# Vector-engine one-hot stage reworked to two steps per instruction, with the end-of-super signal and TensorE issue order adjusted

A Trainium2 kernel in raw Bass, reviewed for correctness before it was run.

## The reference

~~~python
import numpy as np
import jax
import jax.numpy as jnp
def _softmax(x, axis=-1):
    return jax.nn.softmax(x, axis=axis)
def _gelu(x):
    return jax.nn.gelu(x, approximate=True)
def _silu(x):
    return jax.nn.silu(x)
def _sigmoid(x):
    return jax.nn.sigmoid(x)
def _layernorm(x, axis=-1, eps=1e-05):
    m = jnp.mean(x, axis=axis, keepdims=True)
    v = jnp.var(x, axis=axis, keepdims=True)
    return (x - m) / jnp.sqrt(v + eps)
def _scatter_add(tgt, idx, src, axis=0):
    return tgt.at[idx].add(src)
def _segment_sum(src, seg, n):
    return jax.ops.segment_sum(src, seg, n)
kernel_name = 'mk_gnn_resnorm_d1_gnn_r8_71a1ea'
def setup_inputs(seed: int=0):
    np.random.seed(seed)
    _w = jnp.asarray
    def _rec_inputs():
        import jax
        import jax.numpy as jnp
        _gk = jax.random.key(seed)
        x = 0.0001712 + 1 * jax.random.normal(jax.random.fold_in(_gk, 1), (12500, 16), jnp.float32)
        src = jax.random.randint(jax.random.fold_in(_gk, 2), (400000,), 0, 12500, jnp.int32)
        dst = jnp.minimum((12500 * jax.random.uniform(jax.random.fold_in(_gk, 3), (400000,)) ** 2.0).astype(jnp.int32), 99999)
        _o = jnp.argsort(dst, stable=True)
        src = src[_o]
        dst = dst[_o]
        edge_attr_13 = 2.91757e-06 + 0.999892 * jax.random.normal(jax.random.fold_in(_gk, 12), (400000, 13), jnp.float32)
        return (x, src, dst, edge_attr_13)
    x, src, dst, edge_attr_13 = _rec_inputs()
    def _L0_gnn_setup():
        import jax, jax.numpy as jnp
        import numpy as np
        N = 6250
        E = 100000
        NC = 16
        FDIM = 13
        HID = 32
        NREPEATS = 2
        def _gru_cell(x, h, w_ih, w_hh, b_ih, b_hh):
            gi = x @ w_ih.T + b_ih
            gh = h @ w_hh.T + b_hh
            i_r, i_z, i_n = jnp.split(gi, 3, axis=1)
            h_r, h_z, h_n = jnp.split(gh, 3, axis=1)
            r = jax.nn.sigmoid(i_r + h_r)
            z = jax.nn.sigmoid(i_z + h_z)
            n = jnp.tanh(i_n + r * h_n)
            return (1.0 - z) * n + z * h
        key = jax.random.key(seed)
        ks = jax.random.split(key, 10)
        hx = jax.random.normal(ks[0], (N, NC), dtype=jnp.float32)
        edgefeats = jax.random.normal(ks[1], (E, FDIM), dtype=jnp.float32)
        edge_src = jax.random.randint(ks[2], (E,), 0, N, dtype=jnp.int32)
        edge_dst = jax.random.randint(ks[3], (E,), 0, N, dtype=jnp.int32)
        fnet_w1 = jax.random.normal(ks[4], (FDIM, HID), dtype=jnp.float32) * (1.0 / np.sqrt(FDIM))
        fnet_b1 = jnp.zeros((HID,), dtype=jnp.float32)
        fnet_w2 = jax.random.normal(ks[5], (HID, NC * NC), dtype=jnp.float32) * (0.1 / np.sqrt(HID))
        fnet_b2 = jnp.zeros((NC * NC,), dtype=jnp.float32)
        gru_w_ih = jax.random.normal(ks[6], (3 * NC, NC), dtype=jnp.float32) * (1.0 / np.sqrt(NC))
        gru_w_hh = jax.random.normal(ks[7], (3 * NC, NC), dtype=jnp.float32) * (1.0 / np.sqrt(NC))
        gru_b_ih = jnp.zeros((3 * NC,), dtype=jnp.float32)
        gru_b_hh = jnp.zeros((3 * NC,), dtype=jnp.float32)
        return {'hx': hx, 'edgefeats': edgefeats, 'edge_src': edge_src, 'edge_dst': edge_dst, 'fnet_w1': fnet_w1, 'fnet_b1': fnet_b1, 'fnet_w2': fnet_w2, 'fnet_b2': fnet_b2, 'gru_w_ih': gru_w_ih, 'gru_w_hh': gru_w_hh, 'gru_b_ih': gru_b_ih, 'gru_b_hh': gru_b_hh}
    _L0_gnn_all = _L0_gnn_setup()
    _L0_gnn_in = {k: v for k, v in _L0_gnn_all.items() if k in ('fnet_w1', 'fnet_b1', 'fnet_w2', 'fnet_b2', 'gru_w_ih', 'gru_w_hh', 'gru_b_ih', 'gru_b_hh')}
    del _L0_gnn_all
    return {'x': x, 'src': src, 'dst': dst, 'edge_attr_13': edge_attr_13, 'L0_gnn_fnet_w1': _L0_gnn_in['fnet_w1'], 'L0_gnn_fnet_b1': _L0_gnn_in['fnet_b1'], 'L0_gnn_fnet_w2': _L0_gnn_in['fnet_w2'], 'L0_gnn_fnet_b2': _L0_gnn_in['fnet_b2'], 'L0_gnn_gru_w_ih': _L0_gnn_in['gru_w_ih'], 'L0_gnn_gru_w_hh': _L0_gnn_in['gru_w_hh'], 'L0_gnn_gru_b_ih': _L0_gnn_in['gru_b_ih'], 'L0_gnn_gru_b_hh': _L0_gnn_in['gru_b_hh']}
def reference(x, src, dst, edge_attr_13, L0_gnn_fnet_w1, L0_gnn_fnet_b1, L0_gnn_fnet_w2, L0_gnn_fnet_b2, L0_gnn_gru_w_ih, L0_gnn_gru_w_hh, L0_gnn_gru_b_ih, L0_gnn_gru_b_hh):
    import jax
    import jax.numpy as jnp
    def _L0_gnn_ref(hx, edgefeats, edge_src, edge_dst, fnet_w1, fnet_b1, fnet_w2, fnet_b2, gru_w_ih, gru_w_hh, gru_b_ih, gru_b_hh):
        import jax, jax.numpy as jnp
        import numpy as np
        N = 6250
        E = 100000
        NC = 16
        FDIM = 13
        HID = 32
        NREPEATS = 2
        def _gru_cell(x, h, w_ih, w_hh, b_ih, b_hh):
            gi = x @ w_ih.T + b_ih
            gh = h @ w_hh.T + b_hh
            i_r, i_z, i_n = jnp.split(gi, 3, axis=1)
            h_r, h_z, h_n = jnp.split(gh, 3, axis=1)
            r = jax.nn.sigmoid(i_r + h_r)
            z = jax.nn.sigmoid(i_z + h_z)
            n = jnp.tanh(i_n + r * h_n)
            return (1.0 - z) * n + z * h
        n_nodes, nc = hx.shape
        w = jax.nn.relu(edgefeats @ fnet_w1 + fnet_b1) @ fnet_w2 + fnet_b2
        W = w.reshape(-1, nc, nc)
        deg = jax.ops.segment_sum(jnp.ones((edge_dst.shape[0],), hx.dtype), edge_dst, num_segments=n_nodes)
        inv_deg = 1.0 / jnp.maximum(deg, 1.0)
        for _ in range(NREPEATS):
            xj = hx[edge_src]
            m = jnp.einsum('ei,eio->eo', xj, W)
            agg = jax.ops.segment_sum(m, edge_dst, num_segments=n_nodes)
            agg = agg * inv_deg[:, None]
            hx = _gru_cell(agg, hx, gru_w_ih, gru_w_hh, gru_b_ih, gru_b_hh)
        return hx
    x = _layernorm(x + _L0_gnn_ref(x, edge_attr_13, src, dst, L0_gnn_fnet_w1, L0_gnn_fnet_b1, L0_gnn_fnet_w2, L0_gnn_fnet_b2, L0_gnn_gru_w_ih, L0_gnn_gru_w_hh, L0_gnn_gru_b_ih, L0_gnn_gru_b_hh), axis=-1)
    return x
_drawn_inputs = setup_inputs
def setup_inputs(seed=0):
    import zlib
    import numpy as np
    out = dict(_drawn_inputs(seed))
    spreads = {'L0_gnn_fnet_b1': (0.0, 2.0),
     'L0_gnn_fnet_b2': (0.0, 0.1),
     'L0_gnn_gru_b_ih': (0.0, 0.1),
     'L0_gnn_gru_b_hh': (0.0, 0.1)}
    factors = {'edge_attr_13': 3.022, 'L0_gnn_fnet_w1': 3.017}
    for name, (base, spread) in spreads.items():
        noise = np.random.default_rng([zlib.crc32(name.encode()), seed]).standard_normal(out[name].shape)
        drawn = base * np.exp(spread * noise) if base else spread * noise
        out[name] = jnp.asarray(drawn.astype(out[name].dtype))
    for name, factor in factors.items():
        out[name] = (out[name] * factor).astype(out[name].dtype)
    return out
~~~

## The kernel before

This version passed the check below.

Parts that the change does not touch are left out, as marked.

~~~python
from contextlib import ExitStack
import concourse.bass as bass
from concourse import mybir
P = 128
BANK = 512
F32 = mybir.dt.float32
I32 = mybir.dt.int32
U32 = mybir.dt.uint32
ALU = mybir.AluOpType
ACT = mybir.ActivationFunctionType
AX_X = mybir.AxisListType.X
WIN = 10
SPAN = 144
XWIN = 64
TPB = 16
BPS = 4
TPS = TPB * BPS
HT = BPS * 2
HPS = TPS // HT
TSETS = 2
TQ = TPB // TSETS
STEPS_OF = HPS // TSETS
BPR = 2
GROUPS = 8
CNT = 32
SPLIT = 3
AHEAD = 2 * BPS
CHUNK = 12
LN_EPS = 1e-5
BY_PE = ((3, 3, 3, 3, 3, 3, 3, 3), (3, 3, 3, 4, 3, 3, 3, 4))
LEAD = 4
DUO = 2
DUOS = TQ // DUO
ROW32 = 32
LOOP_PAIRS = 7
GT = [max(r[k] for r in BY_PE) for k in range(HPS)]
TG = sum(GT)
SOURCES = [max(GT[k] for k in range(m, HPS, 2)) for m in range(2)]
SLOTS = max(GT)
PICKED = 2560
PARTS = 2
LOW_BITS = 12
AR = 28
KB = 4
WHOLE = 3
TAIL = 64
CUT = 320
SIDE = 64
# ... lines 49 to 53 left out
def gnn_program(nc, x, x_t, src_tiles, src_pe_rows, src_pe_cols, dst_rows, dst_tiles, ef_t, w1_diag, w2_io, w2_oi,
                gates, gate_b, mix_w, out):
    N, C = x.shape
    NSUP = dst_rows.shape[0]
    SE = TPS * P
    EFR = ef_t.shape[1]
    HA = w2_oi.shape[0]
    HID = HA - 1
    WC = C * C
    CA = C + 1
    EDGE_TILES = 3125
    NBLK = NSUP * BPS
    NR = NBLK // BPR
    TPR = TPB * BPR
    NT = NSUP * TPS
    PAIRS = NSUP // 2
    FILL_ROWS = ROW32 - DUO * WIN
    HEAD = P * WHOLE * AR
    TAIL_FULL = (N - HEAD) // AR
    ROUNDS = 2
    NS, RP, JN = 4, 98, 4
    GW = RP * JN
    GN = NS * GW
    HALF = GW // 2
    DEG_ROWS = GROUPS * NS * 2
    RJ = NS * JN
    LAST_P = (N - (GROUPS - 1) * GN - (NS - 1) * GW) // JN
    ZW = 218
# ... lines 82 to 113 left out
    table2 = nc.dram_tensor("h_rows", [GROUPS * GN, C], F32, kind="Internal").ap()
    meta_d = nc.dram_tensor("meta_d", [2, NBLK], I32, kind="Internal").ap()
    base_d = nc.dram_tensor("base_d", [NR, TPR], F32, kind="Internal").ap()
    low_d = nc.dram_tensor("low_d", [NR, BPR], F32, kind="Internal").ap()
    key_d = nc.dram_tensor("key_d", [NSUP, TG * P], I16, kind="Internal").ap()
    h_d = nc.dram_tensor("h_d", [NSUP, P, TPS * HA], F32, kind="Internal").ap()
    shift_d = nc.dram_tensor("shift_d", [TQ, NR, 2 * BPR], F32, kind="Internal").ap()
    with ExitStack() as ctx:
        def sb(name, shape, dt=F32):
            return ctx.enter_context(nc.sbuf_tensor(name, shape, dt))
        def ps(name, shape):
            return ctx.enter_context(nc.psum_tensor(name, shape, F32))
        def sem(name):
            return ctx.enter_context(nc.semaphore(name))
# ... lines 128 to 218 left out
        side_n = spare[:, PICKED:PICKED + GN]
        rows = xg[:].rearrange("p k t c -> p (k t c)")[0:RP, 0:GROUPS * RJ * C].rearrange(
            "p (g j c) -> p g j c", g=GROUPS, j=RJ)
        cent = fan[:].rearrange("p k a b c -> p (k a b c)")[0:RP, 0:GROUPS * RJ * C].rearrange(
            "p (g j c) -> p g j c", g=GROUPS, j=RJ)
        ps_all = ps("ps_all", [P, 8 * BANK])
        ps_p = [ps_all[:, b * BANK:(b + 1) * BANK] for b in (0, 1)]
        ps_h = ps_all[:, 2 * BANK:3 * BANK]
        ps_g = [ps_all[:, b * BANK:b * BANK + AR * C] for b in (3, 6, 5, 2)]
        ps_agg = ps_all[:, 4 * BANK:5 * BANK]
        ps_own = [ps_agg[:, lo:lo + BPS * DUO * CA].rearrange("p (b w) -> p b w", b=BPS)
                  for lo in (TPB * WIN, TPB * WIN + BPS * DUO * CA)]
        ps_mix = ps_all[:, 7 * BANK:8 * BANK]
        ps_x = ps_all[:, 4 * BANK:5 * BANK]
        iota_ps = ps_all[:, 7 * BANK:7 * BANK + SPAN]
        hot = ps_all[:, 7 * BANK + SPAN:7 * BANK + SPAN + 2 * HT * WIN].rearrange(
            "p (k t n) -> p k t n", k=2, n=WIN)
        R_BANK, Z_BANK, IN_BANK0, _, TR_BANK0 = (BANK * b for b in range(5))
        side_banks = [BANK * b for b in (3, 6, 5)]
        ps_inv = ps_all[:, 6 * BANK:7 * BANK]
        I_R, I_Z, I_N, H_R, H_Z, H_N = range(6)
        def rows_of(rnd):
            return CNT + 1 if rnd == 0 else 2 * C
        def side(rnd, b):
            lo = SIDE * (b % 2) if rnd == 0 else 2 * C * b
            return slice(lo, lo + rows_of(rnd))
        def ps_window(rnd, b, bank=4):
            return ps_all[side(rnd, b), bank * BANK:bank * BANK + SPAN]
        def visits(rnd):
            return BPS // 2 if rnd == 0 else 1
        def scattered(rnd, s, b):
            return (visits(0) * NSUP if rnd else 0) + s * visits(rnd) + (b // 2 + 1 if rnd == 0 else 1)
# ... lines 251 to 339 left out
        NET_LOADS = 2 + BPS
        LANES = ((0, WIN), (WIN, WIN), (2 * WIN, WIN), (3 * WIN, ROW32 - 3 * WIN))
        LANE_LOADS = len(LANES) * DUOS - 1
        GRU_LOADS = 3
        SIDES = 3 * NS
        SIDE_FROM, SIDE_EACH = 2, 2
        FILLED_NET = 1
        FILLED_TAIL = 2
        NODE_LOADS = (5, 3)
# ... lines 349 to 381 left out
        def is_first(i, par):
            return isinstance(i, int) and i == 0 and par == 0
        def is_last(i):
            return isinstance(i, int) and i == PAIRS
        def wait_pos(eng, s, value):
# ... lines 387 to 389 left out
        def _(sp):
            def loads_of_later():
# ... lines 392 to 398 left out
                sp.wait_ge(s_meta_w, 32)
                sp.dma_start(meta[0:1, 0:2 * NBLK], meta_d.rearrange("k n -> (k n)").unsqueeze(0)).then_inc(s_meta, 16)
                for q in range(DUOS):
                    for u in range(DUO):
                        lo, many = q * ROW32 + u * WIN, WIN + (FILL_ROWS if u == DUO - 1 else 0)
                        sp.dma_start(slot_of[lo:lo + many, :],
                                     shift_d[DUO * q + u].rearrange("r g -> (r g)").unsqueeze(0)
                                     .to_broadcast([many, NSUP * 2 * BPS])).then_inc(s_slot, 16)
                sp.dma_start(gate_w[:], gates).then_inc(s_gru, 16)
                sp.dma_start(bias[:], gate_b).then_inc(s_gru, 16)
                sp.dma_start(mix[:], mix_w).then_inc(s_gru, 16)
            for rnd in range(ROUNDS):
                def emit(i, par, rnd=rnd):
                    sup = 2 * i + par
                    done = rnd * NSUP + sup - 1
                    buf, _ = ring(rnd, i, par)
                    wait_pos(sp, s_super, done)
                    sp.dma_start(idx[:, buf, :], src_tiles[bass.ds(sup * P, P), :]).then_inc(s_idx[buf], 16)
                    if is_last(i) and rnd == 0:
                        sp.dma_start(h_of, x_t).then_inc(s_mh, 16)
# ... lines 419 to 421 left out
                    if rnd == 0:
                        if is_first(i, par):
                            sp.dma_start(ef[:, buf], ef_t[bass.ds(sup, 1)].rearrange("a r k e -> r (a k) e")).then_inc(
                                s_ef[buf], 16)
                        if not is_last(i):
                            wait_pos(sp, s_h, sup * HPS)
                            sp.dma_start(ef[:, 1 - buf], ef_t[bass.ds(sup + 1, 1)].rearrange("a r k e -> r (a k) e")).then_inc(
                                s_ef[1 - buf], 16)
                    if is_first(i, par) and rnd == 0:
# ... lines 431 to 444 left out
                    if not is_last(i):
# ... lines 446 to 448 left out
                        sp.dma_start(keys[:, 1 - buf, :],
                                     key_d[bass.ds(sup + 1, 1), :].to_broadcast([P, TG * P])).then_inc(
                                         s_keys[1 - buf], 16)
                    if rnd == 0 and isinstance(i, int) and i == 0 and par == 1:
# ... lines 453 to 457 left out
                    if rnd == 0 and isinstance(i, int) and i == 0 and par == 1:
                        sp.wait_ge(s_staged, 1)
                        for lo, many in ((0, SIDE), (SIDE, CNT + 1)):
                            sp.dma_start(acc_all[lo:lo + many, :].rearrange("a (n w) -> a n w", w=ZW),
                                         agg_t[0:many, 1].rearrange("a b c -> a (b c)")[:, 0:ZW].unsqueeze(1)
                                         .to_broadcast([many, (N + SPAN) // ZW, ZW])).then_inc(s_acc, 16)
                    if rnd > 0:
                        if is_first(i, par):
# ... lines 466 to 470 left out
                        sp.dma_start(h_sb[:, buf].rearrange("p t k -> p (t k)"),
                                     h_d[bass.ds(sup, 1)].rearrange("a p w -> p (a w)")).then_inc(s_h_in[buf], 16)
                    if is_first(i, par) and rnd > 0:
                        sp.wait_ge(s_g, pe_total(rnd))
# ... lines 475 to 482 left out
                if rnd == 0:
# ... lines 484 to 487 left out
                    for m in range(2):
                        row = SIDE * m + CNT
                        sp.dma_start(deg_two[:, m], acc_all[row:row + 1, 0:GROUPS * GN].rearrange("a (r w) -> a r w", w=HALF)
                                     ).then_inc(s_deg, 16)
            sp.wait_ge(s_super, ROUNDS * NSUP - 1)
            sp.wait_ge(s_p, (ROUNDS * NSUP - 1) * HPS)
            for c in range(NS):
# ... lines 495 to 503 left out
        def _(pool):
            pool.iota(lane[0:WIN, :], [[1, 1]], base=0, channel_multiplier=1,
                      allow_small_or_imprecise_dtypes=True).then_inc(s_iota, 1)
            pool.iota(iota[:], [[1, SPAN]], base=0, channel_multiplier=0,
                      allow_small_or_imprecise_dtypes=True).then_inc(s_iota, 1)
            pool.iota(neg_key[:, 0:WHOLE], [[-AR, WHOLE]], base=0, channel_multiplier=-AR * WHOLE,
                      allow_small_or_imprecise_dtypes=True).then_inc(s_iota, 1)
            pool.iota(neg_key[0:TAIL, WHOLE:KB], [[0, 1]], base=-HEAD, channel_multiplier=-AR,
                      allow_small_or_imprecise_dtypes=True).then_inc(s_iota, 1)
            pool.wait_ge(s_iota, 4)
            pool.iota(neg_key[TAIL:P, WHOLE:KB], [[0, 1]], base=-HEAD, channel_multiplier=-AR,
                      allow_small_or_imprecise_dtypes=True).then_inc(s_iota, 1)
            pool.wait_ge(s_iota, 5)
            pool.memset(ident[:], 0.0)
# ... lines 518 to 520 left out
            for rnd in range(ROUNDS):
# ... lines 522 to 524 left out
                def emit(i, par, rnd=rnd, rows_of=rows_of):
                    sup = 2 * i + par
                    buf, use = ring(rnd, i, par)
                    pool.wait_ge(s_idx[buf], 16 * use)
                    wait_pos(pool, s_super, rnd * NSUP + sup - 1)
                    for k in range(HPS):
                        if not (rnd == 0 and isinstance(i, int) and i == 0):
# ... lines 532 to 545 left out
                if rnd < ROUNDS - 1:
                    for c in range(NS):
                        pool.wait_ge(s_norm, NS * rnd + c + 1)
                        nodes = acc_all[:, 0:GROUPS * GN].rearrange("a (g n) -> a g n", g=GROUPS)[:, :, c * GW:(c + 1) * GW]
                        pool.memset(nodes, 0.0).then_inc(s_zero, 1)
                    pool.memset(acc_all[:, GROUPS * GN:N + SPAN], 0.0).then_inc(s_zero, 1)
        @block.scalar
        def _(act):
# ... lines 554 to 562 left out
            def relu(sup, buf, k):
                act.wait_ge(s_h, sup * HPS + k + 1)
                act.activation(h_sb[:, buf, k * HT:(k + 1) * HT, :].rearrange("p t k -> p (t k)"),
                               ps_h[:, 0:HT * HA], ACT.Relu).then_inc(s_relu, 1)
            def keep_products(sup, k):
                act.wait_ge(s_p, sup * HPS + k + 1)
                act.copy(pev[:, :, 2 * k:2 * k + 2, :].rearrange("p i u n -> p u i n"),
                         ps_p[k % 2][:, 0:2 * C * WIN].rearrange("p (u i n) -> p u i n", u=2, i=C)).then_inc(s_pev, 1)
            def keep_agg(sup):
                act.wait_ge(s_agg, sup + 1)
                act.copy(agg_sb[:].rearrange("p j q w -> p (j q) w")[:, :, 0:DUO * WIN],
                         ps_agg[:, 0:TPB * WIN].rearrange("p (q w) -> p q w", w=DUO * WIN)).then_inc(s_agg_sb, 1)
            def keep_turned(sup, buf):
                act.wait_ge(s_turn, sup + 1)
                act.copy(agg_t[:, buf].rearrange("p (b j) c -> p j b c", j=TSETS)[:, :, :, 0:C],
                         ps_agg[:, 0:TSETS * BPS * C].rearrange("p (j b c) -> p j b c", j=TSETS, c=C)).then_inc(
                             s_agg_t, 1)
            def src_hots(rnd, i, par, s, k):
# ... lines 581 to 592 left out
                hot_of = src_hot[k % 2][:, :, 0:some * P]
                act.activation(hot_of, hot_of.bitcast(F32), ACT.Relu, bias=1.0, scale=-1.0).then_inc(s_src_hot, some)
            def keep_sides(rnd, k):
                for m in range((k - SIDE_FROM) * SIDE_EACH, (k - SIDE_FROM + 1) * SIDE_EACH):
                    act.wait_ge(s_side, SIDES * rnd + m + 1)
                    act.copy(side_kept(m), ps_all[:, side_banks[m % 3]:side_banks[m % 3] + GW]).then_inc(s_side_kept, 1)
            def pack(rnd, c):
                act.wait_ge(s_mixed, rnd * NS + c + 1)
# ... lines 601 to 618 left out
            act.dma_start(base_b, base_d.rearrange("r t -> (r t)").unsqueeze(0)
                          .to_broadcast([P, NT])).then_inc(s_base_b, 16)
            act.dma_start(low_b, low_d.rearrange("r t -> (r t)").unsqueeze(0)
                          .to_broadcast([P, NBLK])).then_inc(s_base_b, 16)
            for k in range(4, HPS):
                relu(0, 0, k)
# ... lines 625 to 679 left out
        def _(pe):
            pe.wait_ge(s_net, 16 * NET_LOADS)
            def hidden(rnd, i, par, sup, k):
                buf, use = ring(rnd, i, par)
                if k == 0:
                    pe.wait_ge(s_ef[buf], 16 * use)
                wait_pos(pe, s_relu, sup * HPS + k)
                pe.matmul(ps_h[:, 0:HT * HA], ef[:, buf, k, :], w1_sb[:],
                          start=True, stop=True).then_inc(s_h, 1)
            def gather_rows(rnd, s, k):
                for j, (n, _, _) in enumerate(pe_tiles(rnd, k)):
# ... lines 691 to 699 left out
                    last = pe.matmul(ps_g[j], src_hot[k % 2][:, WHOLE, j * P:(j + 1) * P], tail_part,
                                     start=False, stop=True)
                    last.then_inc(s_g, 1)
            def products(sup, buf, k):
                pe.wait_ge(s_fan, sup * HPS + k + 1)
                wait_pos(pe, s_pev, sup * HPS + k - 1)
                for u in range(2):
                    for b in range(BPS):
                        last = pe.matmul(
                            ps_p[k % 2][b * HID:(b + 1) * HID, u * C * WIN:(u + 1) * C * WIN],
                            h_sb[:, buf, k * HT + u * BPS + b, 0:HID],
                            fan[:, k % 2, u * BPS + b].rearrange("p i n -> p (i n)"), start=True, stop=True)
                last.then_inc(s_p, 1)
            def own_sums(rnd, sup, buf, j):
                ca = CA if rnd == 0 else C
                pe.wait_ge(s_hot_sb, sup * HPS + (j + 1) * STEPS_OF)
                wait_pos(pe, s_sums, TSETS * sup + j - 1)
                tiles = xg[:, buf].rearrange("p (j q u b) c -> p j b q u c", j=TSETS, q=DUOS, u=DUO)
                for b in range(BPS):
                    for q in range(DUOS):
                        last = pe.matmul(ps_own[j][q * ROW32:(q + 1) * ROW32, b, 0:DUO * ca], hot_sb[:, j, b, q, :],
                                         tiles[:, j, b, q, :, 0:ca], start=True, stop=True)
                last.then_inc(s_own, 1)
            def aggregate(sup):
                pe.wait_ge(s_pev, (sup + 1) * HPS)
                for i in range(C):
                    lo = (i % 2) * BPS * C
                    last = pe.matmul(ps_agg[lo:lo + BPS * C, 0:TPB * WIN], w2s[:, i, :],
                                     pev[:, i].rearrange("p t n -> p (t n)"), start=(i < 2), stop=(i >= C - 2))
                last.then_inc(s_agg, 1)
            def turn(sup):
                for j in range(TSETS):
# ... lines 732 to 734 left out
            def scatter(rnd, sup, buf, pair, bank=4):
                blocks = (2 * pair, 2 * pair + 1) if rnd == 0 else range(BPS)
                if pair == 0:
                    pe.wait_ge(s_agg_t, sup + 1)
                    pe.wait_ge(s_sums, TSETS * (sup + 1))
                    pe.wait_ge(s_place, sup + 1)
                wait_pos(pe, s_add, sup * BPS + (2 * pair if bank == 4 else 0))
# ... lines 742 to 763 left out
            sums_x = pe.alloc_register("sums_x")
            pe.reg_mov(sums_x, 0)
            for rnd in range(ROUNDS):
                if rnd > 0:
                    pe.wait_ge(s_rows, NS * rnd)
                def emit(i, par, rnd=rnd):
                    s = 2 * i + par
                    sup = rnd * NSUP + s
                    buf, _ = ring(rnd, i, par)
                    if rnd == 0:
                        pe.wait_ge(s_relu, (sup + 1) * HPS)
                    else:
                        pe.wait_ge(s_h_in[buf], 16 * (i + 1))
                    for k in range(HPS):
                        products(sup, buf, k)
                        if rnd == 0 and not is_last(i):
                            hidden(rnd, i + par, 1 - par, sup + 1, k)
                        if not is_first(i, par):
                            if k == 0:
                                pe.wait_ge(s_super, sup)
                                own_sums(rnd, sup - 1, 1 - buf, 1)
                                aggregate(sup - 1)
                            if k == 2:
                                pe.wait_ge(s_sums, TSETS * sup)
                                turn(sup - 1)
                            if k - 4 in range(visits(rnd)):
                                scatter(rnd, sup - 1, 1 - buf, k - 4)
                        if k == 6:
                            if not is_first(i, par):
                                pe.wait_ge(s_add, sup * BPS)
                            own_sums(rnd, sup, buf, 0)
                        if not is_last(i):
                            if is_first(i, par) and k == 0:
                                pe.wait_ge(s_parts, rnd + 1)
                            gather_rows(rnd, s + 1, k)
                        elif k >= SIDE_FROM:
                            side_gates(rnd, k)
                    if is_first(i, par) and rnd == 0:
                        pe.wait_ge(s_more, 1)
                    more = pe.value_load(meta[0:1, bass.ds(s + 2 * NBLK, 1)],
                                         min_val=0, max_val=N // XWIN + 1)
                    with pe.If(more > 0):
                        with pe.Fori(0, BPS) as b:
                            n_x = pe.value_load(meta[0:1, bass.ds(s * BPS + b + NBLK, 1)],
                                                min_val=0, max_val=N // XWIN + 1)
                            with pe.If(n_x > 0):
                                with pe.Fori(0, TPB):
                                    pe.reg_add(tiles_x, tiles_x, 1)
                                    pe.wait_ge(s_stage_x, tiles_x)
                                    pe.matmul(ps_x[0:HA, 0:P], h_x[:], ident[:],
                                              start=True, stop=True).then_inc(s_turn_x, 1)
                                    pe.wait_ge(s_ht_x, tiles_x)
                                    pe.matmul(ps_x[:, P:P + WC], h_xt[:], w2_sb[:],
                                              start=True, stop=True).then_inc(s_w_x, 1)
                                    with pe.Fori(0, n_x):
                                        pe.reg_add(sums_x, sums_x, 1)
                                        pe.wait_ge(s_hot_x, sums_x)
                                        pe.matmul(ps_x[0:CNT + 1, P + WC:P + WC + XWIN], msg_x[:], hot_x[:],
                                                  start=True, stop=True).then_inc(s_sum_x, 1)
                for_supers(pe, emit, LOOP_PAIRS)
                last_sup, (last_buf, _) = rnd * NSUP + NSUP - 1, ring(rnd, PAIRS, 0)
                pe.wait_ge(s_super, last_sup + 1)
                own_sums(rnd, last_sup, last_buf, 1)
                aggregate(last_sup)
                pe.wait_ge(s_sums, TSETS * (last_sup + 1))
                turn(last_sup)
                scatter(rnd, last_sup, last_buf, 0)
# ... lines 831 to 888 left out
        def _(dve):
# ... lines 890 to 894 left out
            dve.memset(w2s[:], 0.0)
            dve.drain().then_inc(s_fill, 1)
            dve.memset(tail_f[0], 0.0)
            dve.drain().then_inc(s_fill, 1)
            dve.memset(eps[:], LN_EPS)
            dve.memset(msg_x[:, 0:CNT], 0.0)
# ... lines 901 to 934 left out
            link(dve.tensor_tensor(base[:], lo_hi[:, 0, :], base[:], ALU.subtract))
            dve.drain().then_inc(s_base, 1)
            dve.tensor_copy(perm[:].rearrange("s q (b j) -> s b j q", j=TSETS),
                            shift[:].rearrange("s (b j q) -> s b j q", b=BPR, j=TSETS))
# ... lines 939 to 950 left out
            dve.wait_ge(s_tab, 10)
            dve.drain().then_inc(s_tab, 1)
            def split_nodes(rnd):
                dve.wait_ge(s_node, 16 * sum(NODE_LOADS[:rnd + 1]))
# ... lines 955 to 965 left out
                for lo in range(0, AR * C, CUT):
# ... lines 967 to 970 left out
                    link(dve.tensor_tensor(tail_part[TAIL:P, lo:hi], whole[TAIL:P], upper[TAIL:P], ALU.subtract))
                dve.drain().then_inc(s_parts, 1)
            split_nodes(0)
            dve.wait_ge(s_dst, 16)
# ... lines 975 to 1003 left out
                dve.wait_ge(s_lane, 16 * LANE_LOADS)
                link(dve.tensor_scalar(slot_of[:], slot_of[:], lane[:, 0:1], None, ALU.add))
            dve.wait_ge(s_iota, 2)
            dve.wait_ge(s_ident, 1)
            by_duo = ident[:].rearrange("p (q w) -> p q w", w=ROW32)[:, :, 0:DUO * WIN].rearrange("p q (u n) -> p u q n", u=DUO)
            in_duo = spread_of[:].rearrange("p (u q) -> p u q", u=DUO)
            link(dve.tensor_reduce(in_duo, by_duo, AX_X, ALU.add))
            dve.tensor_reduce(mask[:], in_duo, AX_X, ALU.add)
            dve.tensor_tensor(fold[:], ident[:, 0:BPS * C], ident[:, BPS * C:2 * BPS * C], ALU.add)
            link(dve.tensor_copy(iota_ps, iota[:]))
            tiles_x = dve.alloc_register("tiles_x")
            dve.reg_mov(tiles_x, 0)
            sums_x = dve.alloc_register("sums_x")
            dve.reg_mov(sums_x, 0)
            start_x = dve.alloc_register("start_x")
            near = iota_ps[:, 0:WIN].unsqueeze(1).to_broadcast([P, HT, WIN])
            def one_hot(rnd, s, k):
                wait_pos(dve, s_hot_sb, (rnd * NSUP + s) * HPS + (k - 1))
                dve.tensor_tensor(hot[:, k % 2], near,
                                  rel[:, bass.ds(s * TPS + k * HT, HT)].unsqueeze(2).to_broadcast([P, HT, WIN]),
                                  ALU.is_equal).then_inc(s_hot, 1)
            def spread(rnd, i, par, sup, k):
                buf, _ = ring(rnd, i, par)
                dve.wait_ge(s_hot, sup * HPS + k + 1)
                wait_pos(dve, s_p, sup * HPS + k - 1)
                dve.wait_ge(s_xg[buf][k], landed(rnd, i, par, k))
                if not is_first(i, par):
                    dve.wait_ge(s_xg_pe, pe_count(rnd, 2 * i + par, sum(BY_PE[rnd][:k + 1])))
                dve.tensor_tensor(fan[:, k % 2],
                                  xg[:, buf, k * HT:(k + 1) * HT, 0:C].unsqueeze(3).to_broadcast([P, HT, C, WIN]),
                                  hot[:, k % 2].unsqueeze(2).to_broadcast([P, HT, C, WIN]),
                                  ALU.mult).then_inc(s_fan, 1)
            def keep_hot(k):
                dve.tensor_copy(hot_sb[:, k // STEPS_OF, :, k % STEPS_OF, 0:DUO * WIN].rearrange("p b (u n) -> p u b n", u=DUO),
                                hot[:, k % 2].rearrange("p (u b) n -> p u b n", u=2)).then_inc(s_hot_sb, 1)
            def keep_own(rnd, sup, buf, j):
                ca = CA if rnd == 0 else C
                mine = agg_t[:, buf].rearrange("p (b j) c -> p j b c", j=TSETS)[:, j, :, C:C + ca]
                first, second = (ps_own[j][:, :, u * ca:(u + 1) * ca] for u in range(DUO))
                dve.wait_ge(s_own, TSETS * sup + j + 1)
                if j == TSETS - 1:
                    dve.wait_ge(s_agg_sb, sup + 1)
                dve.tensor_scalar(mine, first, mask[:, 0:1], None, ALU.mult).then_inc(s_own_first, 1)
                dve.wait_ge(s_own_first, TSETS * sup + j + 1)
                dve.scalar_tensor_tensor(out=mine, in0=second, scalar=mask[:, 1:2], in1=mine, op0=ALU.mult,
                                         op1=ALU.add).then_inc(s_sums, 1)
            def rows_hot(rnd, s):
                wait_pos(dve, s_picked, pe_count(rnd, s, 0))
                dve.tensor_tensor(at_hot[:], iota_ps[:, 0:AR].unsqueeze(1).to_broadcast([P, TG, AR]),
                                  at_pe[:, bass.ds(s * TG, TG)].unsqueeze(2).to_broadcast([P, TG, AR]),
                                  ALU.is_equal).then_inc(s_at_hot, 1)
# ... lines 1055 to 1069 left out
            def places(rnd, s):
                wait_pos(dve, s_sc, scattered(rnd, s, 0) - 1)
                dve.tensor_tensor(place[:], iota_ps.unsqueeze(1).to_broadcast([P, 2 * BPS, SPAN]),
                                  slot_of[:, bass.ds(s * 2 * BPS, 2 * BPS)].unsqueeze(2).to_broadcast(
                                      [P, 2 * BPS, SPAN]),
                                  ALU.is_equal).then_inc(s_place, 1)
            def add_windows(rnd, s, sup, pair):
                for b in (2 * pair, 2 * pair + 1):
                    start = dve.value_load(meta[0:1, bass.ds(s * BPS + b, 1)], min_val=0, max_val=N)
                    if b % 2 == 0:
                        dve.wait_ge(s_sc, scattered(rnd, s, b))
                    wait_pos(dve, s_add, sup * BPS + b)
                    window = acc_all[side(rnd, b), bass.ds(start, SPAN)]
                    dve.tensor_tensor(window, window, ps_window(rnd, b), ALU.add).then_inc(s_add, 1)
            for rnd in range(ROUNDS):
                if rnd > 0:
                    dve.wait_ge(s_zero, (NS + 1) * rnd)
                    link(dve.tensor_copy(iota_ps, iota[:]))
                one_hot(rnd, 0, 0)
                def emit(i, par, rnd=rnd):
                    s = 2 * i + par
                    sup = rnd * NSUP + s
                    buf, _ = ring(rnd, i, par)
                    for k in range(HPS):
                        spread(rnd, i, par, sup, k)
                        if k + 1 < HPS:
                            one_hot(rnd, s, k + 1)
                        elif not is_last(i):
                            one_hot(rnd, s + 1, 0)
                        keep_hot(k)
                        if k in (5, 6) and not is_first(i, par):
                            add_windows(rnd, s - 1, sup - 1, k - 5)
                        if k == 7:
                            keep_own(rnd, sup, buf, 0)
                        if k > 0:
                            if not is_last(i):
                                pick_rows(rnd, s + 1, k - 1, (0, 1))
                        elif not is_first(i, par):
                            pick_rows(rnd, s, HPS - 1, (0, 1))
                        if k == 1 and not is_first(i, par):
                            keep_own(rnd, sup - 1, 1 - buf, 1)
                        if k > 0:
                            if not is_last(i):
                                pick_rows(rnd, s + 1, k - 1, (2, 3))
                                keep_rows(rnd, s + 1, 1 - buf, k - 1)
# ... lines 1115 to 1135 left out
                    with dve.If(more > 0):
# ... lines 1137 to 1143 left out
                        with dve.Fori(0, BPS) as b:
                            n_x = dve.value_load(meta[0:1, bass.ds(s * BPS + b + NBLK, 1)],
                                                 min_val=0, max_val=N // XWIN + 1)
                            with dve.If(n_x > 0):
                                start = dve.value_load(meta[0:1, bass.ds(s * BPS + b, 1)],
                                                       min_val=0, max_val=N)
                                with dve.Fori(0, TPB) as t:
# ... lines 1151 to 1155 left out
                                    dve.tensor_copy(rel_x[:], rel[:, bass.ds(s * TPS + (t * BPS + b), 1)])
                                    dve.drain().then_inc(s_stage_x, 1)
                                    dve.wait_ge(s_turn_x, tiles_x)
                                    dve.tensor_copy(h_xt[:], ps_x[0:HA, 0:P])
                                    dve.drain().then_inc(s_ht_x, 1)
                                    dve.wait_ge(s_w_x, tiles_x)
                                    dve.tensor_tensor(
# ... lines 1163 to 1167 left out
                                    dve.reg_mov(start_x, start)
                                    with dve.Fori(0, n_x):
                                        dve.tensor_scalar(rel_x[:], rel_x[:], -float(XWIN), None, ALU.add)
                                        dve.drain()
                                        dve.tensor_tensor(hot_x[:], iota[:, 0:XWIN],
                                                          rel_x[:].to_broadcast([P, XWIN]), ALU.is_equal)
                                        dve.drain().then_inc(s_hot_x, 1)
                                        dve.reg_add(sums_x, sums_x, 1)
                                        dve.wait_ge(s_sum_x, sums_x)
                                        at_x = dve.snap(start_x, min_val=0, max_val=N)
                                        window = acc_all[0:rows_of(rnd), bass.ds(at_x, XWIN)]
                                        dve.tensor_tensor(window, window,
                                                          ps_x[0:rows_of(rnd), P + WC:P + WC + XWIN], ALU.add)
                                        dve.drain()
                                        dve.reg_add(start_x, start_x, XWIN)
                    dve.drain().then_inc(s_super, 1)
                for_supers(dve, emit, LOOP_PAIRS)
                if rnd == 0:
                    dve.wait_ge(s_h, NSUP * HPS)
                if rnd == ROUNDS - 1:
                    dve.wait_ge(s_xrows, 16 * 2 * NS)
                    link(dve.tensor_reduce(stat[:, 0], xrows, AX_X, ALU.add))
                    link(dve.tensor_scalar(stat[:, 0], stat[:, 0], 1.0 / C, None, ALU.mult))
                    dve.tensor_tensor(xrows, xrows, stat[:, 0].unsqueeze(3).to_broadcast([RP, GROUPS, RJ, C]),
                                      ALU.subtract)
                last, (last_buf, _) = rnd * NSUP + NSUP - 1, ring(rnd, PAIRS, 0)
                places(rnd, NSUP - 1)
                keep_own(rnd, last, last_buf, 1)
                starts = [dve.value_load(meta[0:1, (NSUP - 1) * BPS + b:(NSUP - 1) * BPS + b + 1], min_val=0,
                                         max_val=N) for b in range(BPS)]
                for b in range(BPS):
# ... lines 1199 to 1202 left out
                    dve.tensor_tensor(window, window, ps_window(rnd, b, 6 if rnd == 0 and b >= 2 else 4),
                                      ALU.add).then_inc(s_add, 1)
                dve.drain().then_inc(s_end, 1)
                def mean(c):
                    mean_of = m_of[:, c * GW:(c + 1) * GW]
# ... lines 1208 to 1215 left out
                def before_n(c):
# ... lines 1217 to 1219 left out
                    link(dve.scalar_tensor_tensor(out=t, in0=of_step(side_n, c), scalar=bias[:, 5:6], in1=r,
                                                  op0=ALU.add, op1=ALU.mult))
                    dve.tensor_tensor(t, t, ps_all[:, in_bank(c):in_bank(c) + GW], ALU.add).then_inc(s_pre, 1)
                def new_h(c):
                    t, z, n, h = rz_q[:, c % 2, 0], rz_q[:, c % 2, 1], t_q[:, c % 2], h_of[:, c * GW:(c + 1) * GW]
# ... lines 1225 to 1275 left out
def kernel(x, src, dst, edge_attr_13, L0_gnn_fnet_w1, L0_gnn_fnet_b1, L0_gnn_fnet_w2, L0_gnn_fnet_b2,
# ... lines 1277 to 1282 left out
    N, C = x.shape
    E, FD = edge_attr_13.shape
    HID = L0_gnn_fnet_w1.shape[1]
    HA = HID + 1
    SE = TPS * P
    NSUP = -(-E // SE)
# ... lines 1289 to 1316 left out
    arrays = {
# ... lines 1318 to 1329 left out
        "gate_b": lay(np.tile(np.concatenate([np.asarray(b).reshape(3, C) for b in
# ... lines 1331 to 1334 left out
    aps = {k: nc.dram_tensor("in_" + k, a.shape, mybir.dt.from_np(a.dtype), kind="ExternalInput").ap()
           for k, a in arrays.items()}
    out = nc.dram_tensor("out_0", (N, C), F32, kind="ExternalOutput").ap()
# ... lines 1338 to 1341 left out
~~~

## The change

The Vector engine spends many short instructions per super on building one-hot windows and copying them to SBUF. This version builds two steps at a time into a four-slot `hot` area in PSUM bank 7, and copies two steps at a time into `hot_sb`, halving both counts. It also replaces the per-super `drain` behind `s_super` with a wait on `s_fan` and a `nop`, so the pipe is not emptied at each super. On TensorE, `hidden` for the next super now comes after the sums, the turn and the scatter, so that their consumers get results sooner.

~~~diff
--- before.py
+++ after.py
@@ -230,10 +230,10 @@
                   for lo in (TPB * WIN, TPB * WIN + BPS * DUO * CA)]
         ps_mix = ps_all[:, 7 * BANK:8 * BANK]
         ps_x = ps_all[:, 4 * BANK:5 * BANK]
         iota_ps = ps_all[:, 7 * BANK:7 * BANK + SPAN]
-        hot = ps_all[:, 7 * BANK + SPAN:7 * BANK + SPAN + 2 * HT * WIN].rearrange(
-            "p (k t n) -> p k t n", k=2, n=WIN)
+        hot = ps_all[:, 7 * BANK + SPAN:7 * BANK + SPAN + 4 * HT * WIN].rearrange(
+            "p (k t n) -> p k t n", k=4, n=WIN)
         R_BANK, Z_BANK, IN_BANK0, _, TR_BANK0 = (BANK * b for b in range(5))
         side_banks = [BANK * b for b in (3, 6, 5)]
         ps_inv = ps_all[:, 6 * BANK:7 * BANK]
         I_R, I_Z, I_N, H_R, H_Z, H_N = range(6)
@@ -711,10 +711,10 @@
                             fan[:, k % 2, u * BPS + b].rearrange("p i n -> p (i n)"), start=True, stop=True)
                 last.then_inc(s_p, 1)
             def own_sums(rnd, sup, buf, j):
                 ca = CA if rnd == 0 else C
-                pe.wait_ge(s_hot_sb, sup * HPS + (j + 1) * STEPS_OF)
-                wait_pos(pe, s_sums, TSETS * sup + j - 1)
+                pe.wait_ge(s_hot_sb, sup * (HPS // 2) + (j + 1) * STEPS_OF // 2)
+                wait_pos(pe, s_sums, TSETS * sup + j)
                 tiles = xg[:, buf].rearrange("p (j q u b) c -> p j b q u c", j=TSETS, q=DUOS, u=DUO)
                 for b in range(BPS):
                     for q in range(DUOS):
                         last = pe.matmul(ps_own[j][q * ROW32:(q + 1) * ROW32, b, 0:DUO * ca], hot_sb[:, j, b, q, :],
@@ -775,10 +775,8 @@
                     else:
                         pe.wait_ge(s_h_in[buf], 16 * (i + 1))
                     for k in range(HPS):
                         products(sup, buf, k)
-                        if rnd == 0 and not is_last(i):
-                            hidden(rnd, i + par, 1 - par, sup + 1, k)
                         if not is_first(i, par):
                             if k == 0:
                                 pe.wait_ge(s_super, sup)
                                 own_sums(rnd, sup - 1, 1 - buf, 1)
@@ -791,8 +789,10 @@
                         if k == 6:
                             if not is_first(i, par):
                                 pe.wait_ge(s_add, sup * BPS)
                             own_sums(rnd, sup, buf, 0)
+                        if rnd == 0 and not is_last(i):
+                            hidden(rnd, i + par, 1 - par, sup + 1, k)
                         if not is_last(i):
                             if is_first(i, par) and k == 0:
                                 pe.wait_ge(s_parts, rnd + 1)
                             gather_rows(rnd, s + 1, k)
@@ -1015,28 +1015,33 @@
             dve.reg_mov(tiles_x, 0)
             sums_x = dve.alloc_register("sums_x")
             dve.reg_mov(sums_x, 0)
             start_x = dve.alloc_register("start_x")
-            near = iota_ps[:, 0:WIN].unsqueeze(1).to_broadcast([P, HT, WIN])
-            def one_hot(rnd, s, k):
-                wait_pos(dve, s_hot_sb, (rnd * NSUP + s) * HPS + (k - 1))
-                dve.tensor_tensor(hot[:, k % 2], near,
-                                  rel[:, bass.ds(s * TPS + k * HT, HT)].unsqueeze(2).to_broadcast([P, HT, WIN]),
+            near = iota_ps[:, 0:WIN].unsqueeze(1).to_broadcast([P, 2 * HT, WIN])
+            def hot_of(d):
+                return hot[:, 2 * (d % 2):2 * (d % 2) + 2].rearrange("p k t n -> p (k t) n")
+            def one_hots(rnd, s, d):
+                wait_pos(dve, s_hot_sb, (rnd * NSUP + s) * (HPS // 2) + (d - 1))
+                dve.tensor_tensor(hot_of(d), near,
+                                  rel[:, bass.ds(s * TPS + 2 * d * HT, 2 * HT)].unsqueeze(2).to_broadcast(
+                                      [P, 2 * HT, WIN]),
                                   ALU.is_equal).then_inc(s_hot, 1)
             def spread(rnd, i, par, sup, k):
                 buf, _ = ring(rnd, i, par)
-                dve.wait_ge(s_hot, sup * HPS + k + 1)
+                dve.wait_ge(s_hot, sup * (HPS // 2) + k // 2 + 1)
                 wait_pos(dve, s_p, sup * HPS + k - 1)
                 dve.wait_ge(s_xg[buf][k], landed(rnd, i, par, k))
                 if not is_first(i, par):
                     dve.wait_ge(s_xg_pe, pe_count(rnd, 2 * i + par, sum(BY_PE[rnd][:k + 1])))
                 dve.tensor_tensor(fan[:, k % 2],
                                   xg[:, buf, k * HT:(k + 1) * HT, 0:C].unsqueeze(3).to_broadcast([P, HT, C, WIN]),
-                                  hot[:, k % 2].unsqueeze(2).to_broadcast([P, HT, C, WIN]),
+                                  hot[:, k % 4].unsqueeze(2).to_broadcast([P, HT, C, WIN]),
                                   ALU.mult).then_inc(s_fan, 1)
-            def keep_hot(k):
-                dve.tensor_copy(hot_sb[:, k // STEPS_OF, :, k % STEPS_OF, 0:DUO * WIN].rearrange("p b (u n) -> p u b n", u=DUO),
-                                hot[:, k % 2].rearrange("p (u b) n -> p u b n", u=2)).then_inc(s_hot_sb, 1)
+            def keep_hots(d):
+                first = 2 * (d % 2)
+                dve.tensor_copy(hot_sb[:, d // 2, :, first:first + 2, 0:DUO * WIN].rearrange(
+                                    "p b q (u n) -> p q u b n", u=DUO),
+                                hot_of(d).rearrange("p (q u b) n -> p q u b n", q=2, u=2)).then_inc(s_hot_sb, 1)
             def keep_own(rnd, sup, buf, j):
                 ca = CA if rnd == 0 else C
                 mine = agg_t[:, buf].rearrange("p (b j) c -> p j b c", j=TSETS)[:, j, :, C:C + ca]
                 first, second = (ps_own[j][:, :, u * ca:(u + 1) * ca] for u in range(DUO))
@@ -1084,20 +1089,21 @@
             for rnd in range(ROUNDS):
                 if rnd > 0:
                     dve.wait_ge(s_zero, (NS + 1) * rnd)
                     link(dve.tensor_copy(iota_ps, iota[:]))
-                one_hot(rnd, 0, 0)
+                one_hots(rnd, 0, 0)
                 def emit(i, par, rnd=rnd):
                     s = 2 * i + par
                     sup = rnd * NSUP + s
                     buf, _ = ring(rnd, i, par)
                     for k in range(HPS):
                         spread(rnd, i, par, sup, k)
-                        if k + 1 < HPS:
-                            one_hot(rnd, s, k + 1)
+                        if k % 2 == 0:
+                            keep_hots(k // 2)
+                        elif k + 1 < HPS:
+                            one_hots(rnd, s, (k + 1) // 2)
                         elif not is_last(i):
-                            one_hot(rnd, s + 1, 0)
-                        keep_hot(k)
+                            one_hots(rnd, s + 1, 0)
                         if k in (5, 6) and not is_first(i, par):
                             add_windows(rnd, s - 1, sup - 1, k - 5)
                         if k == 7:
                             keep_own(rnd, sup, buf, 0)
@@ -1179,9 +1185,10 @@
                                         dve.tensor_tensor(window, window,
                                                           ps_x[0:rows_of(rnd), P + WC:P + WC + XWIN], ALU.add)
                                         dve.drain()
                                         dve.reg_add(start_x, start_x, XWIN)
-                    dve.drain().then_inc(s_super, 1)
+                    dve.wait_ge(s_fan, (sup + 1) * HPS)
+                    dve.nop(nofuse=True).then_inc(s_super, 1)
                 for_supers(dve, emit, LOOP_PAIRS)
                 if rnd == 0:
                     dve.wait_ge(s_h, NSUP * HPS)
                 if rnd == ROUNDS - 1:
~~~

## The check

The check is the build for the chip, then a run in the instruction-level simulator with its race detector on. The run must end, and the outputs must be finite and agree with the reference within bounds. The ways it can end:

A. it passes
B. a data race: two accesses to the same memory (SBUF, PSUM or DRAM) that nothing orders, a PSUM bank conflict among them
C. a semaphore race: a wait that different increments can meet, or an increment or clear that is not ordered with a wait and can change what the wait sees
D. deadlock or hang: instructions wait on each other for ever, whether the build finds the cycle, the simulator stops, or the run times out
E. NaN or inf turns up in an output or on the way
F. wrong values: finite, but they differ from the reference by more than the check allows
G. a read of memory that was never written or still holds another tile's data, or an access out of bounds
H. the build refuses the kernel: no space, an operand or instruction that the hardware rules do not allow, or a check of the builder such as low-precision accumulation
I. the chip stops the program with an error

## The review, before the run

**Space and indices.** `hot` now covers columns 144 to 144 + 4·80 = 464 of bank 7, inside 512. `hot_of(d)` gives slots 0,1 or 2,3. Steps k = 0..7 read `k % 4`, which matches d = k//2. `keep_hots(d)` fills `hot_sb[:, d//2, :, first:first+2]`: d = 0,1 give j = 0 with q = 0..3, and d = 2,3 give j = 1. Both sides are [P,2,2,4,10].

The output has four free dimensions that do not merge (steps 32, 10, 128, 1). The Trainium skill (SBUF page) describes operands with a 4-D layout besides the partitions, so a copy should take it. No visible copy used four before.

**Counts.** HPS = 8, so `s_hot` and `s_hot_sb` each rise by 4 per super. `one_hots(rnd, 0, 0)` plus three in each super plus the next super's first gives 49·4 per round. `spread` waits for 4·sup + k//2 + 1. `own_sums` waits for 4·sup + 2 or 4·sup + 4. All agree.

**Reuse of `hot`.** `one_hots(d)` is issued at k = 2d−1 and waits only for `keep_hots(d-2)`, which now comes before `spread(2d-3)`. That leaves a read of the second slot uncovered by `s_hot_sb`. It is closed elsewhere: `spread(2d-1)` has already waited for `s_p` ≥ 8·sup + 2d−2. So `products(2d-3)` is finished, and that had waited for `spread(2d-3)`. The same holds across supers.

**Reuse of `hot_sb`.** j = 0 is rewritten at k = 0, after `keep_own(sup, 0)` waited for `s_own` at k = 7. j = 1 is rewritten at k = 4, after `keep_own` at k = 1.

**`xg` seen by `own_sums`.** `keep_hots(1)` is issued after `spread(2)`, so `s_hot_sb` no longer proves that step 3 has landed. On TensorE `products(sup, 6)` comes first and waits for `spread(6)`, whose predecessors waited for every earlier landing. For j = 1, `s_super` follows all eight spreads.

**`s_super` without `drain`.** The Trainium skill (PSUM page) says a trailing nop is no completion signal, so each reliance on it needs another cover.
- `idx`, `xg` reads by `spread`: `dve.wait_ge(s_fan, (sup + 1) * HPS)` covers them, also for the later `keep_rows` on the same engine.
- - Bank 4: `keep_own(sup-1, 0)` may still run when `s_super` rises, if `sup-1` is a round's last super. `own_sums(sup-1, 1)` now waits for `TSETS * sup + j`, exactly that reader's increment. For j = 0 it waits for the previous super's `keep_own` at k = 1, which comes earlier than k = 6, so no cycle.
- `add_windows`: TensorE waits for `s_add` at k = 6, before the next super.
- Overflow path: the final `window` add is followed by `dve.drain()`, so its `ps_x`, `h_sb` and `acc_all` accesses finish before the nop.
- `agg_t`, `place`, `at_hot`: their visible uses are chained by `s_sums`, `s_sc` and `s_picked`.

**Moved `hidden`.** Round 1 has no `hidden`, so its waits are not needed to order the shared part. Bank 2 is shared with `ps_g[3]`, used only in round 1.

A cycle would need ScalarE to put work TensorE now waits for behind `relu(sup+1, k)`. At k = 2, `products` already depends on `keep_own(sup-1, 1)` and so on `keep_agg`, so nothing new arises. At k = 0, `aggregate` needs `keep_products(sup-1, 7)`. At k = 4, `scatter` needs `keep_turned`. Their natural places are before the matching `relu`, but that loop is left out.

**Numerics.** The same 0/1 values and the same matmul operands are used; nothing changes.

**Least trust:** ScalarE's unseen order against the later `hidden`, then the four-dimension copy, then unseen users of `s_super`.

A 73%, B 9%, C 2%, D 7%, E 1%, F 2%, G 1%, H 4%, I 1%.

Forecast: A.

## The result

The version passed the check. It also gave the right result on a Trainium2 chip.

## An earlier try

An earlier version of this change failed with a data race:

~~~text
PsumBankConflict: PSUM bank conflict (core 0): PE WRITE(ps_all) and the earlier DVE READ(ps_all) both use PSUM bank 4, partitions 0-31, and nothing orders them: the earlier instruction is DVE instruction #2936 and engine PE is only synchronized with DVE instructions through #2935. Two engines may not access one 2048-byte PSUM bank within the same 32-partition quadrant at the same time, reads included and whether or not their bytes overlap (here partitions 0-127 on DVE and 0-31 on PE): the bank is one single-ported RAM per partition and the hardware does not arbitrate. On trn2 the NEFF runs to completion and NRT reports TRAINIUM_NC_ERROR_TYPE_PSUM_COLLISION (NRT_EXEC_COMPLETED_WITH_ERR, code 1004), a colliding read can return corrupted data and a colliding Activation or DVE write is mostly dropped; measured for every pairing of a PE write, an Activation read or write and a DVE read or write in one block, clean across quadrants and across banks. Order the two with a semaphore wait, or put them on different banks. (neuron-cc's scheduler fences such pairs, in a pass concourse does not run; Tile serializes the accesses to each PSUM bank.)
[cut]
~~~

From that version to this one:

~~~diff
--- before.py
+++ after.py
@@ -707,19 +707,19 @@
                     for b in range(BPS):
                         last = pe.matmul(
                             ps_p[k % 2][b * HID:(b + 1) * HID, u * C * WIN:(u + 1) * C * WIN],
                             h_sb[:, buf, k * HT + u * BPS + b, 0:HID],
                             fan[:, k % 2, u * BPS + b].rearrange("p i n -> p (i n)"), start=True, stop=True)
                 last.then_inc(s_p, 1)
             def own_sums(rnd, sup, buf, j):
                 ca = CA if rnd == 0 else C
                 pe.wait_ge(s_hot_sb, sup * (HPS // 2) + (j + 1) * STEPS_OF // 2)
-                wait_pos(pe, s_sums, TSETS * sup + j - 1)
+                wait_pos(pe, s_sums, TSETS * sup + j)
                 tiles = xg[:, buf].rearrange("p (j q u b) c -> p j b q u c", j=TSETS, q=DUOS, u=DUO)
                 for b in range(BPS):
                     for q in range(DUOS):
                         last = pe.matmul(ps_own[j][q * ROW32:(q + 1) * ROW32, b, 0:DUO * ca], hot_sb[:, j, b, q, :],
                                          tiles[:, j, b, q, :, 0:ca], start=True, stop=True)
                 last.then_inc(s_own, 1)
             def aggregate(sup):
                 pe.wait_ge(s_pev, (sup + 1) * HPS)
                 for i in range(C):
~~~

## Which parts matter

Each of these was run through the same check:

- the change without its part at lines 715 to 780 (from `pe.wait_ge(s_hot_sb, sup * HPS + (j + 1) * STEPS_OF)`) of the kernel before: failed with a data race ("PsumBankConflict: PSUM bank conflict (core 0): Activation READ(ps_all) and the earlier PE WRITE(ps_all) both use PSUM bank 2, partitions 0-31, and nothing orders them: the earlier instruction is PE instruction #18 and engine Activation is only synchronized with PE instructions through #17. Two engines may not access one 2048-byte PSUM bank within the same 32-partition quadrant at the same time, reads included and whether or not their bytes overlap (here partitions 0-127 on PE and 0-127 on Activation): the bank is one single-ported RAM per partition and t")

## Why

**Bank 4 between `keep_own` and the next `own_sums`: the decisive place.** The kernel before ended each super with `dve.drain().then_inc(s_super, 1)`. TensorE waits for `s_super` before `own_sums(rnd, sup - 1, 1 - buf, 1)`, so the drain also finished the Vector reads of `ps_own`. The new signal is `dve.nop(nofuse=True)` behind a wait on `s_fan`, and `spread` raises `s_fan` at k = 7 before `keep_own` is issued. The Trainium skill (PSUM — Partial Sum Buffer) says a nop's increment waits only for earlier instructions to be dispatched.

For the call after the loop at a round's end, `own_sums(rnd, last_sup, last_buf, 1)`, the order now comes from `wait_pos(pe, s_sums, TSETS * sup + j)`. Let S be the super passed in. `keep_own(S, 0)` raises `s_sums` to 2S + 1 and `keep_own(S, 1)` raises it to 2S + 2. For j = 1 the wait is 2S + 1, the increment of the last `keep_own` read of bank 4 before this call; the overflow path's later reads of `ps_x` are followed by `dve.drain()`.

The earlier try waited for 2S, met one increment too soon. It failed with a conflict on "PSUM bank 4" between a PE write to partitions 0-31 and a DVE read of partitions 0-127. That fits the first row group of `own_sums` and the full-height read in `keep_own`. The one-line difference between that version and this one settles it.

For j = 0 the new wait is 2S, raised by `keep_own(S - 1, 1)`. TensorE already waits for that value at k == 2 or, for the first super of round 1, at the end of round 0, so this call was covered either way. No cycle arises, because both increments come earlier in Vector code order than anything that needs these sums.

**Reuse of `hot`.** `one_hots(d)` overwrites slots last read by `keep_hots(d - 2)` and by spreads 2d − 4 and 2d − 3. Its own wait, 4·sup + d − 1, covers `keep_hots(d - 2)`. Spread 2d − 3 is covered because `spread(2d - 1)` already waited for `s_p` ≥ 8·sup + 2d − 2. That means `products(2d - 3)` ended, which needs that spread. Issuing `one_hots` before the odd spread would remove that cover (not run).

**Reuse of `hot_sb`.** No wait in `keep_hots` names its reader. Half 0 is rewritten at k = 0, after `keep_own` waited for `s_own` at k = 7. Half 1 is rewritten at k = 4, after `keep_own` at k = 1. If a `keep_own` is moved past those points, the cover has to be worked out again: for half 1 the `s_p` wait of `spread(3)` also follows `own_sums` on TensorE (not run).

**Counts.** `s_hot` and `s_hot_sb` rise by four a super, and the waits use `HPS // 2` and `STEPS_OF // 2`. With the old threshold, `own_sums(0, 1)` would wait for 8 at k = 0 of super 1, when only super 0's four have certainly come. That should hang (not run).

**Bank 2 and `hidden`.** The run with lines 715 to 780 left out failed on bank 2, which holds `ps_h`. Those lines contain both old waits of `own_sums` and the early `hidden` call, while the added `hidden` call lies after them. Read literally, that run issues `hidden` twice per step. The second write passes the same `s_relu` wait as the first, while `relu` waits only for the first `s_h`. The message fits: Activation is synchronized one PE instruction short.

**Not settled.** That run shows the removal and the insertion of `hidden` belong together. It tests neither the later position nor the new waits alone. ScalarE's order lies in lines left out, so only the pass closes it. No run isolates the `s_fan` wait before the nop.

## On a chip

By the tool message above the hardware does not arbitrate a PSUM bank, so a pair that the detector missed could appear as wrong data or code 1004. Here the version also gave the right result on a Trainium2 chip. How many runs that covers and whether the change is faster are not shown.

## The review in hindsight

The forecast was right. The deciding step was to treat the nop as no completion signal and to look for another cover for each thing the drain had ordered. For bank 4 the review wrote that "`own_sums(sup-1, 1)` now waits for `TSETS * sup + j`, exactly that reader's increment". The earlier try, one lower in that wait, failed on bank 4 with a PE write against a DVE read, so this was a true weak point.

It also found that `s_hot_sb` alone leaves the second slot of `hot` uncovered, and closed that with the `s_p` wait in `spread`.

One line is thin: "`agg_t`, `place`, `at_hot`: their visible uses are chained by `s_sums`, `s_sc` and `s_picked`" quotes no wait and no number. The place it trusted least, ScalarE's order against the later `hidden`, could not be checked in the printed lines; the pass closes it.

## What to carry to other kernels

When a drain that feeds a semaphore is replaced by a nop, list every access the drain also ordered, against other engines, DMAs and later instructions of the same engine, and look for a wait that cannot be met before that access has finished. Compute the threshold with the semaphore's numbers: here one too low left TensorE free to write a PSUM bank that the Vector engine might still be reading. When a producer's call is moved, check that it is issued exactly once per count its consumer waits for.
